# A change to a kernel

A Trainium2 kernel in raw Bass. Each change is traced through the code before it is run; then its result is given, and at the end why.

## The inputs

From the reference program:

~~~python
kernel_name = 'mk_conv_preact_d2_conv_nhwc64_85dc10'
_drawn_inputs = setup_inputs
def setup_inputs(seed: int = 0):
    np.random.seed(seed)
    _w = jnp.asarray
    def _rec_inputs():
        import jax
        import jax.numpy as jnp
        _gk = jax.random.key(seed)
        x = -0.000125 + 0.9999 * jax.random.normal(jax.random.fold_in(_gk, 1), (8, 256, 256, 64), jnp.float32)
        return x
    x = _rec_inputs()
    def _L0_conv_setup():
        import jax, jax.numpy as jnp
        import numpy as np
        MODES = 16
        DIMS = 2
        WIDTH = 64
        key = jax.random.key(seed)
        k1, k2, k3, k4 = jax.random.split(key, 4)
        scale = 1.0 / (np.sqrt(2.0) * WIDTH * WIDTH)
        bound = np.sqrt(1.0 / WIDTH)
        x = jax.random.normal(k1, (8, 256, 256, WIDTH), dtype=jnp.float32)
        conv = scale * jax.random.normal(k2, (2, MODES, MODES, WIDTH, WIDTH), dtype=jnp.float32)
        skip_kernel = jax.random.uniform(k3, (WIDTH, WIDTH), minval=-bound, maxval=bound, dtype=jnp.float32)
        skip_bias = jax.random.uniform(k4, (WIDTH,), minval=-bound, maxval=bound, dtype=jnp.float32)
        return {'x': x, 'conv': conv, 'skip_kernel': skip_kernel, 'skip_bias': skip_bias}
    _L0_conv_all = _L0_conv_setup()
    _L0_conv_in = {k: v for k, v in _L0_conv_all.items() if k in ('conv', 'skip_kernel', 'skip_bias', )}
    del _L0_conv_all
    def _L1_conv_setup():
        import jax, jax.numpy as jnp
        import numpy as np
        def _complex_matmul_2d(a, w):
            wr, wi = (w[..., 0], w[..., 1])
            ar, ai = (jnp.real(a), jnp.imag(a))
            out_r = jnp.einsum('bixy,ioxy->boxy', ar, wr) - jnp.einsum('bixy,ioxy->boxy', ai, wi)
            out_i = jnp.einsum('bixy,ioxy->boxy', ai, wr) + jnp.einsum('bixy,ioxy->boxy', ar, wi)
            return out_r + 1j * out_i
        key = jax.random.key(seed)
        ks = jax.random.split(key, 5)
        B, M, N, C, NM = (16, 256, 256, 64, 32)
        x = jax.random.normal(ks[0], (B, M, N, C), dtype=jnp.float32)
        fw_scale = 1.0 / (C * C) ** 0.5 * 0.5
        fw1 = jax.random.normal(ks[1], (C, C, NM, NM, 2), dtype=jnp.float32) * fw_scale
        fw2 = jax.random.normal(ks[2], (C, C, NM, NM, 2), dtype=jnp.float32) * fw_scale
        W = jax.random.normal(ks[3], (C, C), dtype=jnp.float32) * (1.0 / C ** 0.5)
        b = jnp.zeros((C,), dtype=jnp.float32)
        return {'x': x, 'fw1': fw1, 'fw2': fw2, 'W': W, 'b': b}
    _L1_conv_all = _L1_conv_setup()
    _L1_conv_in = {k: v for k, v in _L1_conv_all.items() if k in ('fw1', 'fw2', 'W', 'b', )}
    del _L1_conv_all
    return {
        "x": x,
        "L0_conv_conv": _L0_conv_in["conv"],
        "L0_conv_skip_kernel": _L0_conv_in["skip_kernel"],
        "L0_conv_skip_bias": _L0_conv_in["skip_bias"],
        "L1_conv_fw1": _L1_conv_in["fw1"],
        "L1_conv_fw2": _L1_conv_in["fw2"],
        "L1_conv_W": _L1_conv_in["W"],
        "L1_conv_b": _L1_conv_in["b"],
    }
def setup_inputs(seed=0):
    import zlib
    import numpy as np
    out = dict(_drawn_inputs(seed))
    spreads = {'L1_conv_b': (0.0, 0.1)}
    factors = {'L0_conv_conv': 200.0, 'L1_conv_fw1': 200.0, 'L1_conv_fw2': 200.0, 'L1_conv_W': 200.0}
    for name, (base, spread) in spreads.items():
        noise = np.random.default_rng([zlib.crc32(name.encode()), seed]).standard_normal(out[name].shape)
        drawn = base * np.exp(spread * noise) if base else spread * noise
        out[name] = jnp.asarray(drawn.astype(out[name].dtype))
    for name, factor in factors.items():
        out[name] = (out[name] * factor).astype(out[name].dtype)
    return out
~~~

## The kernel

This version passes the check below. Parts that the changes do not touch are left out, as marked.

~~~python
from contextlib import ExitStack
import numpy as np
import concourse.bass as bass
from concourse import mybir
F32 = mybir.dt.float32
F16 = mybir.dt.float16
ALU = mybir.AluOpType
ACT = mybir.ActivationFunctionType
AX = mybir.AxisListType
N = 256
C = 64
P = 128
# ... lines 13 to 20 left out
KC = 4
OH = C // 2
class Memory:
    def __init__(self, nc):
        self.nc, self.stack = nc, ExitStack()
    def sb(self, name, shape, dt=F32):
        return self.stack.enter_context(self.nc.sbuf_tensor(name, shape, dt))
    def ps(self, name, shape, dt=F32):
        return self.stack.enter_context(self.nc.psum_tensor(name, shape, dt))
# ... lines 30 to 35 left out
def load_constants(nc, pairs):
    with Memory(nc) as m:
        landed = m.sem("constants_landed")
        with nc.Block() as block:
            @block.sync
            def _(sp):
# ... lines 42 to 44 left out
def pass_1(nc, B, x, modes_x, gram, rows_dft, cols_dft, eye):
    with Memory(nc) as m:
        stage = [[m.sb(f"stage{s}_{i}", [P, CW, C]) for i in range(QUADS)] for s in range(2)]
        parts = [m.sb(f"parts{s}", [P, QUADS, CW, 2 * C], F16) for s in range(2)]
        rows = [m.sb(f"rows{i}", [P, C, P]) for i in range(2)]
        turned = m.sb("rows_turned", [P, P, C])
        modes = m.sb("modes", [P, K1 // 2, 2 * K1])
        row_ps = [m.ps(f"row_ps{i}", [P, ROW_W, C]) for i in range(2)]
        gram_ps = m.ps("gram_ps", [P, 512])
        turn_ps = [m.ps(f"turn_ps{i}", [P, TURN_C, P]) for i in range(2)]
        mode_ps = [m.ps(f"mode_ps{i}", [P, K1 // 4, 2 * K1]) for i in range(2)]
        landed = [[m.sem(f"stage_landed{s}_{i}") for i in range(QUADS)] for s in range(2)]
# ... lines 57 to 80 left out
        def _(sp):
            with sp.Fori(0, B) as b:
                for t in range(STEPS):
                    for i in range(QUADS):
                        hh, blk = divmod(i, 2)
                        sp.wait_ge(low, (b * STEPS + t) * QUADS + i + 1)
                        sp.dma_start(
                            stage[t % 2][i][:, :, :],
                            x[bass.ds(b, 1), hh * P:(hh + 1) * P, blk * P + t * CW:blk * P + (t + 1) * CW, :]
# ... lines 90 to 93 left out
        def _(act):
# ... lines 95 to 106 left out
            def take_turn(b, s):
# ... lines 108 to 111 left out
                nc.scalar.activation(turned[:, :, c:c + TURN_C], turn_ps[0][:, :, :].rearrange("p c n -> p n c"),
# ... lines 113 to 118 left out
            def store_modes(b, last):
                act.wait_ge(modes_taken, 2 * b + 4)
                for q in range(2):
                    dst = modes_x[b:b + 1] if last else modes_x[bass.ds(b, 1), :, :, :, :]
# ... lines 123 to 154 left out
        def _(dve):
# ... lines 156 to 163 left out
            def split(b, t, i):
                dve.wait_ge(high, (b * STEPS + t) * QUADS + i + 1)
                v = parts[t % 2]
                nc.vector.tensor_tensor(v[:, i, :, C:2 * C], stage[t % 2][i][:, :, :], v[:, i, :, 0:C],
                                        ALU.subtract).then_inc(low, 1)
# ... lines 169 to 175 left out
            def take_turn(b, s):
# ... lines 177 to 180 left out
                nc.vector.tensor_copy(turned[:, :, c:c + TURN_C],
                                      turn_ps[1][:, :, :].rearrange("p c n -> p n c")).then_inc(turn_taken[1], 1)
            def take_gram(b):
                dve.wait_ge(parts_used, (b + 1) * STEPS + 2)
                nc.vector.tensor_copy(gram[:, bass.ds(b, 1), :].rearrange("p o c -> p (o c)"),
                                      gram_ps[:, 0:2 * C]).then_inc(gram_taken, 1)
            def take_modes(b):
                dve.wait_ge(modes_ready, 2 * b + 3)
                dve.wait_ge(modes_stored, 32 * b + 1)
                nc.vector.tensor_scalar(modes[:, K1 // 4:, :], mode_ps[1][:, :, :], 1 / 256, None,
                                        ALU.mult).then_inc(modes_taken, 1)
# ... lines 192 to 218 left out
        def _(pe):
            def row_products(b, t, half):
                pe.wait_ge(rows_taken[half], b * STEPS + t + 1)
                v = parts[t % 2]
                n = 0
                for hh in range(HALVES):
                    if half == 0:
                        pe.wait_ge(low, (b * STEPS + t) * QUADS + 2 * (hh + 1) + 2 * QUADS)
                    for p, q in ((0, 0), (0, 1), (1, 0)):
                        for blk in range(2):
                            last = nc.tensor.matmul(
                                row_ps[half][blk * C:(blk + 1) * C, :, :], rows_dft[:, hh, q, :],
                                v[:, 2 * hh + blk, half * ROW_W:(half + 1) * ROW_W, p * C:(p + 1) * C],
# ... lines 232 to 234 left out
            def gram_products(b, t, half):
                if t == 0 and half == 0:
                    pe.wait_ge(gram_taken, b + 1)
                for w in range(half * ROW_W, (half + 1) * ROW_W):
                    for hh in range(HALVES):
                        first = (t, w, hh) == (0, 0, 0)
                        final = (t, w, hh) == (STEPS - 1, CW - 1, HALVES - 1)
                        for blk in range(2):
                            col = parts[t % 2][:, 2 * hh + blk, w, :]
                            last = nc.tensor.matmul(gram_ps[blk * C:(blk + 1) * C, 0:2 * C], col[:, 0:C], col,
                                                    start=first, stop=final)
                if half == 1:
# ... lines 247 to 257 left out
            def columns(b, s):
# ... lines 259 to 261 left out
                for kp in range(s * KP_STEP, (s + 1) * KP_STEP):
# ... lines 263 to 266 left out
                    for blk in range(2):
                        for ri in range(2):
                            at = blk * C + ri * K1 + 2 * kp
                            last = nc.tensor.matmul(mode_ps[i][:, j, :],
                                                    turned[:, at:at + 2, :].rearrange("p k c -> p (k c)"),
# ... lines 272 to 275 left out
            def image(b, parity, lag, last):
                for t in range(STEPS):
                    for half in range(2):
                        row_products(b, t, half)
                        gram_products(b, t, half)
                        s = 2 * t + half
# ... lines 282 to 295 left out
def norm_0(nc, B, gram, apply, modes_x, planes_d, x1_modes, fw, fw_first, w):
    MODES = K0 * K0
    MC = 64
    MB = 32
    XB = 8
    xm = x1_modes
    with Memory(nc) as m:
# ... lines 303 to 310 left out
        A = m.sb("A", [P, B, C])
# ... lines 312 to 315 left out
        S = m.sb("S", [C, 2, K0, B, K0])
# ... lines 317 to 320 left out
        xm_parts = [m.sb(f"xm_parts{i}", [C, 2, 512], F16) for i in range(2)]
        plane_parts = m.sb("plane_parts", [B * K0, 3, 2, K0, C], F16)
        zeros = m.sb("zeros", [B * (K1 - K0), (ROWS - COS_0) * C], F16)
        ps_products = m.ps("ps_products", [P, 512])
        ps_small = m.ps("ps_small", [P, 512])
        ps_mix = [m.ps(f"ps_mix{i}", [P, 512]) for i in range(2)]
        ps_apply = [m.ps(f"ps_apply{i}", [P, 512]) for i in range(2)]
        ps_plane = [m.ps(f"ps_plane{i}", [P, XB, C]) for i in range(2)]
# ... lines 329 to 343 left out
        apply_ready = m.sem("apply_ready")
# ... lines 345 to 355 left out
        zeroed = m.sem("plane_zeroed")
# ... lines 357 to 361 left out
        BANKS = MODES // MB
# ... lines 363 to 372 left out
        def _(sp):
# ... lines 374 to 389 left out
                    for part in range(2):
                        sp.dma_start(planes_d[:, part, g, 0:K0, row:row + K0 - first, :].rearrange("b y k c -> b y (k c)"),
                                     plane_parts[:, plane, part, first:, :].rearrange("p k c -> p (k c)"),
                                     ).then_inc(planes_stored, 16)
            for i in range(2):
                sp.wait_ge(x1_ready[i], B // 2)
            sp.wait_ge(planes_stored, 16 * 8)
            sp.wait_ge(fw_landed, 32)
        @block.gpsimd
# ... lines 399 to 407 stand in the diff
                                   zeros[:, :]).then_inc(zeros_stored, 16)
            for t in range(6):
                pool.wait_ge(plane_taken, 2 * (t + 1))
                high, low = plane_slots(t)
                nc.gpsimd.tensor_tensor(low, planes[t % 2][:, :, :], high, ALU.subtract).then_inc(plane_split, 1)
            pool.wait_ge(zeros_stored, 16 * 4)
        @block.scalar
        def _(act):
            for b in range(B):
                act.dma_start(xm[C:, b, 0:K0, :, :], modes_x[b, :, 0:K0]).then_inc(modes_landed, 16)
            for n in range(2):
# ... lines 419 to 426 left out
                def high(t):
                    nc.scalar.activation(xm_parts[t % 2][:, 0, :], piece(t), ACT.Copy, scale=1 / 16).then_inc(xm_high, 1)
# ... lines 429 to 431 left out
                for t in range(PIECES):
                    act.wait_ge(U_ready, t + 1)
                    nc.scalar.activation(piece(t), ps_apply[t % 2][0:C, :], ACT.Copy).then_inc(U_taken, 1)
# ... lines 435 to 443 left out
        def _(dve):
            count = [0]
            def step(ins):
                count[0] += 1
                ins.then_inc(chain, 1)
                dve.wait_ge(chain, count[0])
            def norm(n, rows):
                dve.wait_ge(means_ready, n + 1)
                step(nc.vector.tensor_copy(means[0:rows, :, :].rearrange("p s b -> p (s b)"), ps_small[0:rows, 0:2 * B]))
                step(nc.vector.tensor_tensor(var[0:rows, :], means[0:rows, 0, :], means[0:rows, 0, :], ALU.mult))
                step(nc.vector.tensor_tensor(var[0:rows, :], means[0:rows, 1, :], var[0:rows, :], ALU.subtract))
                nc.vector.tensor_scalar(var[0:rows, :], var[0:rows, :], 0.0, EPS, ALU.max, ALU.add).then_inc(var_ready, 1)
                dve.wait_ge(std_ready, n + 1)
                step(nc.vector.reciprocal(rstd[0:rows, :], std[0:rows, :]))
                step(nc.vector.tensor_tensor(std[0:rows, :], rstd[0:rows, :], rstd[0:rows, :], ALU.mult))
                step(nc.vector.tensor_tensor(std[0:rows, :], std[0:rows, :], var[0:rows, :], ALU.mult))
                step(nc.vector.tensor_scalar(std[0:rows, :], std[0:rows, :], -0.5, 1.5, ALU.mult, ALU.add))
                step(nc.vector.tensor_tensor(rstd[0:rows, :], rstd[0:rows, :], std[0:rows, :], ALU.mult))
                nc.vector.scalar_tensor_tensor(out=shift[0:rows, :], in0=means[0:rows, 0, :], scalar=-1.0,
                                               in1=rstd[0:rows, :], op0=ALU.mult, op1=ALU.mult).then_inc(shift_ready, 1)
                dve.wait_ge(shift_ready, n + 1)
            dve.wait_ge(products_ready, 1)
            step(nc.vector.tensor_copy(products[:, :, :].rearrange("p b c -> p (b c)"), ps_products[:, 0:B * C]))
            for b in range(B):
                ins = nc.vector.tensor_tensor(scratch[:, b, :], products[:, b, :], w["eye_twice"][:, :], ALU.mult)
            step(ins)
            step(nc.vector.tensor_reduce(sums[:, 1, :], scratch[:, :, :], AX.X, ALU.add))
            step(nc.vector.tensor_scalar(sums[:, 1, :], sums[:, 1, :], 1 / N / N, None, ALU.mult))
            dve.wait_ge(modes_landed, 32 * B)
            nc.vector.tensor_scalar(sums[:, 0, :], xm[:, :, 0, 0, 0], 1 / N, None, ALU.mult).then_inc(sums_ready, 1)
            norm(0, P)
            for b in range(B):
                ins = nc.vector.scalar_tensor_tensor(out=A[:, b, :], in0=w["skip"][:, :], scalar=rstd[:, b:b + 1],
                                                     in1=w["eye_twice"][:, :], op0=ALU.mult, op1=ALU.add)
            ins.then_inc(A_ready, 1)
            for b in range(B):
                for d in range(2):
                    rows = slice(d * C, (d + 1) * C)
                    for r in range(2):
                        src = xm[rows, b, 0:K0, r if d == 0 else 1 - r, 0:K0]
                        dst = mixed_in[rows, :, r, b].rearrange("p (x y) -> p x y", x=K0)
                        nc.vector.tensor_scalar(dst, src, rstd[rows, b:b + 1], -1.0 if (d, r) == (1, 0) else 1.0,
                                                ALU.mult, ALU.mult)
            dve.wait_ge(const_ready, 1)
            step(nc.vector.tensor_scalar(const[:, :], ps_small[0:C, 64:64 + B], w["skip_bias"][:, 0:1], float(N),
                                         ALU.add, ALU.mult))
            for d in range(2):
                rows = slice(d * C, (d + 1) * C)
                ins = nc.vector.scalar_tensor_tensor(out=mixed_in[rows, 0, d, :], in0=shift[rows, :], scalar=float(N),
# ... lines 493 to 506 stand in the diff
            for t in range(BANKS):
                for n in pieces_of(t):
                    dve.wait_ge(xm_high, n + 1)
                    v = xm_parts[n % 2]
                    nc.vector.scalar_tensor_tensor(out=v[:, 1, :], in0=piece(n), scalar=1 / 16, in1=v[:, 0, :],
                                                   op0=ALU.mult, op1=ALU.subtract).then_inc(xm_split, 1)
                dve.wait_ge(mix_ready, t + 1)
                for odd in range(2):
                    v = ps_mix[t % 2][odd * C:(odd + 1) * C, 0:MB * B].rearrange("p (k r b) -> p k r b", r=2, b=B)
                    for r in range(2):
                        for x0 in range(MB // K0):
                            modes = v[:, x0 * K0 // 2:(x0 + 1) * K0 // 2, r, :].rearrange("p k b -> p b k")
                            nc.vector.tensor_copy(S[:, r, t * MB // K0 + x0, :, odd::2], modes)
                            ins = nc.vector.tensor_scalar(S_weighted[:, r, t * MB // K0 + x0, :, odd::2], modes, 2.0, None,
                                                          ALU.mult)
                ins.then_inc(mix_taken, 1)
            dve.wait_ge(mix_taken, BANKS)
            step(nc.vector.tensor_tensor(S[:, 0, 0, :, 0], S[:, 0, 0, :, 0], const[:, :], ALU.add))
# ... lines 525 to 527 left out
            step(nc.vector.tensor_copy(S_weighted[:, :, :, :, 0], S[:, :, :, :, 0]))
            step(nc.vector.tensor_scalar(flat(S_real), flat(S_weighted), 0.5, None, ALU.mult))
            nc.vector.tensor_copy(S_real[:, 0, 0, :, 0], S[:, 0, 0, :, 0])
            step(nc.vector.memset(S_real[:, 1, 0, :, 0], 0.0))
            dve.wait_ge(U_taken, 4 * B)
            for b in range(B):
                for r in range(2):
                    ins = nc.vector.tensor_tensor(xm[0:C, b, 0:K0, r, 0:K0], xm[0:C, b, 0:K0, r, 0:K0],
                                                  S_real[:, r, :, b, :], ALU.add)
            step(ins)
            for b in range(B):
                for r in range(2):
                    ins = nc.vector.scalar_tensor_tensor(out=S_real[:, r, :, b, :], in0=xm[0:C, b, 0:K0, r, 0:K0],
                                                         scalar=2.0, in1=S_real[:, r, :, b, :], op0=ALU.mult,
                                                         op1=ALU.subtract)
            step(ins)
            step(nc.vector.tensor_tensor(flat(S_real), flat(S_real), flat(S_weighted), ALU.mult))
            step(nc.vector.tensor_reduce(cross_sum[:, :], S_real[:, :, :, :, :].rearrange("p r x b y -> p b (r x) y"),
                                         AX.XY, ALU.add))
            dve.wait_ge(square_ready, 1)
            step(nc.vector.tensor_tensor(cross_sum[:, :], cross_sum[:, :], ps_small[0:C, 128:128 + B], ALU.add))
            nc.vector.tensor_scalar(sums[0:C, 0, :], xm[0:C, :, 0, 0, 0], 1 / N, None, ALU.mult).then_inc(sums_ready, 1)
            nc.vector.tensor_scalar(sums[0:C, 1, :], cross_sum[:, :], 1 / N / N, None, ALU.mult).then_inc(sums_ready, 1)
            norm(1, C)
            nc.vector.scalar_tensor_tensor(out=xm[0:C, :, 0, 0, 0], in0=means[0:C, 0, :], scalar=float(-N),
                                           in1=xm[0:C, :, 0, 0, 0], op0=ALU.mult, op1=ALU.add).then_inc(centered, 1)
            dve.wait_ge(centered, 1)
            for b in range(0, B, 2):
                v = xm[0:C, b, :, :, :].rearrange("p x r y -> p (x r y)")
                nc.vector.tensor_scalar(v, v, rstd[0:C, b:b + 1], None, ALU.mult).then_inc(x1_ready[0], 1)
        @block.tensor
        def _(pe):
# ... lines 560 to 564 left out
            nc.tensor.matmul(ps_small[:, 0:2 * B], w["pair_mean"][:, :], sums[:, :, :].rearrange("p s b -> p (s b)"),
                             start=True, stop=True).then_inc(means_ready, 1)
            pe.wait_ge(shift_ready, 1)
            nc.tensor.matmul(ps_small[0:C, 64:64 + B], w["skip"][0:C, :], shift[0:C, :],
                             start=True, stop=True).then_inc(const_ready, 1)
            pe.wait_ge(A_ready, 1)
            for b in range(B):
                last = nc.tensor.matmul(ps_products[0:C, b * C:(b + 1) * C], products[0:C, b, :], A[0:C, b, :],
                                        start=True, stop=True)
            last.then_inc(GA_ready, 1)
# ... lines 575 to 586 stand in the diff
            for t in range(BANKS):
                k = t * MB // MC
                if t * MB % MC == 0:
                    pe.wait_ge(weights_landed[k % 2], 32 * (k // 2 + 1))
                if t >= 2:
                    pe.wait_ge(mix_taken, t - 1)
                for j in range(MB):
                    mode = t * MB + j
                    last = nc.tensor.matmul(ps_mix[t % 2][j % 2 * C:(j % 2 + 1) * C, j // 2 * 2 * B:(j // 2 + 1) * 2 * B],
# ... lines 596 to 623 left out
def mixing_1(nc, B, x1_modes, fw, fw_first, mixed):
    SL = 2
    MG = K1 // 4
# ... lines 627 to 629 left out
    BANKS = 4
    TURN = 8
    with Memory(nc) as m:
# ... lines 633 to 636 left out
        ps = [m.ps(f"mix_ps{i}", [P, MG, 2 * OH]) for i in range(BANKS)]
        landed = [m.sem(f"fw_landed{i}") for i in range(SL)]
        zeroed = m.sem("zeroed")
# ... lines 640 to 657 left out
        def _(sp):
# ... lines 659 to 676 left out
        def _(act):
# ... lines 678 to 695 left out
        def _(pool):
# ... lines 697 to 701 left out
            for i in range(KC):
                nc.gpsimd.memset(blocks[i][0:C, 1, :, :, :], 0.0).then_inc(zeroed, 1)
                place(i)
            nc.gpsimd.memset(zeros[:, :], 0.0).then_inc(zeroed, 1)
            pool.wait_ge(zeroed, KC + 1)
# ... lines 707 to 714 left out
        def _(pe):
            with pe.Fori(0, K1 // TURN) as t:
                for i in range(TURN // KC):
                    for part in range(PASSES):
                        n = i * PASSES + part
                        pe.wait_ge(landed[n % SL], 32 * (t * (TURN // KC * PASSES // SL) + n // SL + 1))
                        for k in range(KC):
                            step = n * KC + k
                            if part == 0:
                                pe.wait_ge(placed_0, t * TURN + i * KC + k + 1)
                                pe.wait_ge(placed_1, t * TURN + i * KC + k + 1)
                                if step < KC:
                                    pe.wait_ge(zeroed, k + 1)
                                    pe.wait_ge(zeroed_1, k + 1)
                            pe.wait_ge(taken, t * (TURN * PASSES) + step + 1)
                            for g in range(MG):
                                for j in range(4):
                                    y = MG * j + g
                                    last = nc.tensor.matmul(
                                        ps[step % BANKS][32 * j:32 * j + R, g, :],
# ... lines 735 to 738 left out
        def quadrants():
            return [slice(32 * j, 32 * j + R) for j in range(4)] if R < 32 else [slice(0, P)]
        @block.vector
        def _(dve):
# ... lines 743 to 752 left out
            for chunk in range(CHUNKS_1):
# ... lines 754 to 757 left out
                for part in range(PASSES):
                    for k in range(KC):
                        step = part * KC + k
                        dve.wait_ge(ready, chunk * CHUNK_STEPS + step + 1)
                        for rows in quadrants():
                            last = nc.vector.tensor_copy(out[i][rows, :, k, part * 2 * OH:(part + 1) * 2 * OH],
                                                         ps[step % BANKS][rows, :, :])
# ... lines 765 to 771 left out
S1 = slice(2, P, 4)
C1_AGAIN = slice(3, P, 4)
C0 = slice(0, P, 8)
S0 = slice(1, P - 8, 8)
C1_FIRST = P - 7
def spread(j, n):
    return slice(j, j + 8 * (n - 1) + 1, 8)
PARTS_IN = 8
def relay_part(nc, D, by_channel, n):
    part = slice(n * C // PARTS_IN, (n + 1) * C // PARTS_IN)
    v = by_channel[:, part, :]
# ... lines 783 to 789 left out
def project_1(nc, B, mixed, planes_d, w, D, by_channel, planes_landed, planes_turned):
    Q = K1 // 4 + 1
    STEP = 3
# ... lines 793 to 796 left out
    with Memory(nc) as m:
# ... lines 798 to 800 left out
        turned = [m.sb(f"turned{i}", [P, STEP, P]) for i in range(2)]
        out = [m.sb(f"project_out{i}", [P, 2, 2, 2, Q, C], F16) for i in range(2)]
        ps_turn = [m.ps(f"ps_turn{i}", [P, STEP, P]) for i in range(2)]
        ps_out = [m.ps(f"ps_out{i}", [P, STEP, 2, C]) for i in range(4)]
# ... lines 805 to 843 left out
        def _(sp):
# ... lines 845 to 854 left out
        def _(pool):
            for b in range(B):
# ... lines 857 to 861 left out
                if 2 <= b < 2 + PARTS_IN // 2:
                    for n in range(2 * (b - 2), 2 * (b - 1)):
                        relay_part(nc, D, by_channel, n).then_inc(planes_turned, 1)
# ... lines 865 to 867 left out
        def _(dve):
            def combine(b):
# ... lines 870 to 873 left out
                for f in range(2):
                    nc.vector.tensor_tensor(T[f][:, :, 0, :], v[:, f, 0, :, :, 0], v[:, f, 1, :, :, 1],
                                            ALU.subtract).then_inc(combined, 1)
                    nc.vector.tensor_tensor(T[f][:, :, 1, :], v[:, f, 0, :, :, 1], v[:, f, 1, :, :, 0],
                                            ALU.add).then_inc(combined, 1)
            def add_up(b):
# ... lines 880 to 882 left out
                for h, op in enumerate((ALU.add, ALU.subtract)):
# ... lines 884 to 892 left out
            for b in range(B):
                for s in range(STEPS):
# ... lines 895 to 897 left out
                    for g in range(2):
                        last = nc.vector.scalar_tensor_tensor(out=low[:, g], in0=ps_out[n % 4][:, :, g, :],
                                                              scalar=PROJECT_SCALE, in1=high[:, g], op0=ALU.mult,
                                                              op1=ALU.subtract)
# ... lines 902 to 907 left out
        def _(pe):
# ... lines 909 to 920 left out
            for n in range(B * STEPS):
# ... lines 922 to 926 left out
                for j in range(STEP):
                    h = (n % STEPS * STEP + j) // Q
                    first = n % STEPS == 0 and j == 0
                    last = nc.tensor.matmul(ps_out[n % 4][:, j, :, :].rearrange("p a c -> p (a c)"),
                                            turned[n % 2][:, j, :], w["project"][:, h, :], start=True, stop=not first)
# ... lines 932 to 936 left out
        def _(act):
            def take_turn(n):
# ... lines 939 to 941 left out
                nc.scalar.activation(turned[n % 2][:, :, :], ps_turn[n % 2][:, :, :], ACT.Copy).then_inc(turn_taken, 1)
# ... lines 943 to 960 left out
WB = 128
BLOCKS = N // WB
COPIES = 7
W2 = 32
UW = 8
UNITS = W2 // UW
CHUNKS = HALVES * N // W2
U = CHUNKS * UNITS
UB = U // BLOCKS
X_SLOTS = 4
Y_SLOTS = 4
GC = 4
GROUPS_2 = C // GC
LAST_TABLES = ("eye", "waves_w", "waves_h1", "waves_h0")
TURN_GROUPS = 2
PARTS_2 = GROUPS_2 // TURN_GROUPS
TILE_SHAPE = [P, WB // UW, C, UW]
def pass_2(nc, B, x, y, apply, planes, w, D, by_channel, planes_landed, planes_turned):
    with Memory(nc) as m:
        high_tile = [m.sb(f"high_tile{t}", TILE_SHAPE, F16) for t in range(BLOCKS)]
        low_tile = [m.sb(f"low_tile{t}", TILE_SHAPE, F16) for t in range(BLOCKS)]
        tile_0 = [m.sb(f"tile_0{t}", TILE_SHAPE, F16) for t in range(BLOCKS)]
        x_in = [m.sb(f"x_in{i}", [P, W2, C]) for i in range(X_SLOTS)]
        turned = [m.sb(f"x_turned{i}", [P, 2, UW // 2, P], F16) for i in range(2)]
        relu = [m.sb(f"relu{i}", [P, UW, C]) for i in range(2)]
# ... lines 986 to 992 stand in the diff
        col_high = m.sem("col_high")
        col_taken = m.sem("col_taken")
        tiles_filled = m.sem("tiles_filled")
        x_landed = [m.sem(f"x_landed{i}") for i in range(X_SLOTS)]
        turn_ready = m.sem("x_turn_ready")
        turn_high = m.sem("x_turn_high")
        turn_split = m.sem("x_turn_split")
        wave_ready = m.sem("wave_ready")
        relu_ready = m.sem("relu_ready")
        y_ready = m.sem("y_ready")
        y_done = m.sem("y_done")
        y_stored = [m.sem(f"y_stored{i}") for i in range(Y_SLOTS)]
        block = m.stack.enter_context(nc.Block())
        def chunk_at(ch):
            return ch // HALVES, ch % HALVES
# ... lines 1008 to 1010 left out
        def group_number(b, t, g):
            return (b * BLOCKS + t) * GROUPS_2 + g
        @block.sync
        def _(sp):
            def load(b, ch):
                wq, hh = chunk_at(ch)
                sp.wait_ge(turn_ready, (b * CHUNKS + ch + 1) * UNITS)
                sp.dma_start(x_in[ch % X_SLOTS][:, :, :],
                             x[bass.ds(b, 1), hh * P:(hh + 1) * P, wq * W2:(wq + 1) * W2, :]
                             .rearrange("o h w c -> h (o w) c")).then_inc(x_landed[ch % X_SLOTS], 16)
            def load_planes(b):
                v = planes[bass.ds(b, 1)].rearrange("o q g y k c -> (o q g y) k c")
                sp.wait_ge(planes_turned, PARTS_2 * b)
                sp.dma_start(D[:, :, :], v).then_inc(planes_landed, 16)
            def fill_tiles(b, t):
                sp.wait_ge(col_taken, group_number(b, t, GROUPS_2 - 1) + 3)
                high, low, zero = high_tile[t], low_tile[t], tile_0[t]
                for dst, src in ((low[C1_AGAIN], high[S1]),
                                 (zero[spread(0, K0)], high[C0]), (zero[spread(1, K0 - 1)], high[S0]),
                                 (zero[spread(2, K0)], low[C0]), (zero[spread(3, K0 - 1)], low[S0]),
                                 (zero[spread(4, K0 - 1)], high[spread(8, K0 - 1)]), (zero[spread(5, K0 - 1)], high[S0])):
                    sp.dma_start(dst, src).then_inc(tiles_filled, 16)
            def image(b, last):
                for ch in range(CHUNKS):
                    wq, hh = chunk_at(ch)
                    sp.wait_ge(y_done, b * U + (ch + 1) * UNITS + 2)
                    sp.dma_start(y[bass.ds(b, 1), hh * P:(hh + 1) * P, wq * W2:(wq + 1) * W2, :]
                                 .rearrange("o h w c -> h (o w) c"),
                                 y_out[ch % Y_SLOTS][:, :, :]).then_inc(y_stored[ch % Y_SLOTS], 16)
                    if ch + X_SLOTS < CHUNKS:
                        load(b, ch + X_SLOTS)
                    elif not last:
                        load(b + 1, ch + X_SLOTS - CHUNKS)
                    if (ch + 1) * UNITS == GROUPS_2:
# ... lines 1045 to 1047 left out
                    if (ch + 1) * UNITS == UB + GROUPS_2 and not last:
                        fill_tiles(b + 1, 0)
            for i in range(Y_SLOTS):
                sp.sem_inc(y_stored[i], 1)
            for n in range(X_SLOTS):
                load(0, n)
            sp.wait_ge(tiles_cleared, BLOCKS)
            fill_tiles(0, 0)
            for b in range(B):
                image(b, b == B - 1)
            for i in range(Y_SLOTS):
                sp.wait_ge(y_stored[i], 16 * B * CHUNKS // Y_SLOTS + 1)
        def columns_of(v, g):
            return v[:, :, g * GC:(g + 1) * GC, :].rearrange("p k c w -> p k (c w)")
        def column_bank(g):
            return ps_col[g % 2][:, :, :, :].rearrange("p k c w -> p k (c w)")
        @block.gpsimd
        def _(pool):
            for t in range(BLOCKS):
                nc.gpsimd.memset(tile_0[t][:, :, :, :], 0.0).then_inc(tiles_cleared, 1)
            for b in range(1, B):
                pool.wait_ge(planes_landed, 16 * (b + 1))
                pool.wait_ge(col_ready, group_number(b - 1, BLOCKS - 1, GROUPS_2 - 1) + 1)
                for n in range(PARTS_2):
                    relay_part(nc, D, by_channel, n).then_inc(planes_turned, 1)
        @block.scalar
        def _(act):
            def columns(b, t, g):
                act.wait_ge(col_ready, group_number(b, t, g) + 1)
                nc.scalar.activation(columns_of(high_tile[t], g), column_bank(g), ACT.Copy, scale=1 / 16).then_inc(col_high, 1)
            def split(b, u):
                act.wait_ge(turn_ready, b * U + u + 1 + X_SLOTS * UNITS)
                act.wait_ge(y_ready, b * U + u + 1)
                nc.scalar.activation(turned[u % 2][:, 0, :, :], ps_turn[u % 2][:, :, :], ACT.Copy).then_inc(turn_high, 1)
            def image(b, last):
                for u in range(U):
                    if u + 1 < U:
                        split(b, u + 1)
                    elif not last:
                        split(b + 1, 0)
                    act.wait_ge(wave_ready, b * U + u + 1)
                    act.wait_ge(y_done, b * U + u + 1)
                    nc.scalar.activation(relu[u % 2][:, :, :], ps_wave[u % 2][:, :, :].rearrange("p c w -> p w c"), ACT.Relu,
                                         scale=1 / 16).then_inc(relu_ready, 1)
                    if group_of(u):
                        ahead, t, g = group_of(u)
                        if not ahead:
                            columns(b, t, g)
                        elif not last:
                            columns(b + 1, t, g)
            act.sem_inc(relu_ready, 2)
            for g in range(GROUPS_2):
                columns(0, 0, g)
            split(0, 0)
            for b in range(B):
                image(b, b == B - 1)
        @block.vector
        def _(dve):
            dve.sem_inc(col_taken, 2)
            dve.sem_inc(turn_split, 2)
            dve.sem_inc(y_done, 2)
            def columns(b, t, g):
                dve.wait_ge(col_high, group_number(b, t, g) + 1)
                nc.vector.scalar_tensor_tensor(out=columns_of(low_tile[t], g), in0=column_bank(g),
                                               scalar=1 / 16, in1=columns_of(high_tile[t], g),
                                               op0=ALU.mult, op1=ALU.subtract).then_inc(col_taken, 1)
            def split(b, u):
                dve.wait_ge(turn_high, b * U + u + 1)
                v = turned[u % 2]
                nc.vector.tensor_tensor(v[:, 1, :, :], ps_turn[u % 2][:, :, :], v[:, 0, :, :],
                                        ALU.subtract).then_inc(turn_split, 1)
            def image(b, last):
                for u in range(U):
                    if u + 1 < U:
                        split(b, u + 1)
                    elif not last:
                        split(b + 1, 0)
                    ch, j = divmod(u, UNITS)
                    if group_of(u):
                        ahead, t, g = group_of(u)
                        if not ahead:
                            columns(b, t, g)
                        elif not last:
                            columns(b + 1, t, g)
                    if j == 0:
# ... lines 1133 to 1142 stand in the diff
            for b in range(B):
                image(b, b == B - 1)
        @block.tensor
        def _(pe):
            pe.sem_inc(turn_ready, X_SLOTS * UNITS)
            pe.sem_inc(y_ready, 2)
            def turn(b, u):
                ch, j = divmod(u, UNITS)
                if j == 0:
                    pe.wait_ge(x_landed[ch % X_SLOTS], 16 * (b * (CHUNKS // X_SLOTS) + ch // X_SLOTS + 1))
                pe.wait_ge(turn_split, b * U + u + 1)
                for k in range(UW // 2):
                    at = j * UW + 2 * k
                    last = nc.tensor.transpose(ps_turn[u % 2][:, k, :], x_in[ch % X_SLOTS][:, at:at + 2, :]
                                               .rearrange("p w c -> p (w c)"), w["eye"][:, :])
                last.then_inc(turn_ready, 1)
            def columns(b, t, g):
                pe.wait_ge(col_taken, group_number(b, t, g) + 1)
                if t == 0 and g % TURN_GROUPS == 0:
                    pe.wait_ge(planes_turned, PARTS_2 * b + g // TURN_GROUPS + 1)
                for c in range(GC):
                    for q in range(2):
                        last = nc.tensor.matmul(ps_col[g % 2][:, :, c, :], by_channel[:, g * GC + c, :],
                                                w["waves_w"][:, q, t * WB:(t + 1) * WB], start=(q == 0), stop=(q == 1))
                last.then_inc(col_ready, 1)
            def image(b, last):
                for u in range(U):
                    ch, j = divmod(u, UNITS)
                    wq, hh = chunk_at(ch)
                    t = u // UB
                    w0 = wq * W2 + j * UW - t * WB
                    high, low, zero = (v[t][:, w0 // UW, :, :] for v in (high_tile, low_tile, tile_0))
                    if u + 1 < U:
                        turn(b, u + 1)
                    elif not last:
                        turn(b + 1, 0)
                    if u % UB == 0:
                        pe.wait_ge(tiles_filled, 16 * COPIES * (b * BLOCKS + t + 1))
                    pe.wait_ge(relu_ready, b * U + u + 1)
                    for q, v in enumerate((high, low)):
                        mm = nc.tensor.matmul(ps_wave[u % 2][:, :, :], w["waves_h1"][:, hh, q, :], v,
# ... lines 1184 to 1190 stand in the diff
                            columns(b, tt, g)
                        elif not last:
                            columns(b + 1, tt, g)
# ... lines 1194 to 1203 stand in the diff
            turn(0, 0)
            for b in range(B):
                image(b, b == B - 1)
def dft_constants():
    def parts(a):
        hi = a.astype(np.float16)
        return np.stack([hi, (a - hi).astype(np.float16)], -2)
    def angle(n, k):
        return 2 * np.pi * ((n[:, None] * k[None, :]) % N) / N
# ... lines 1213 to 1233 left out
    t["waves_h1"] = e
# ... lines 1235 to 1239 left out
    t["waves_h0"] = e
# ... lines 1241 to 1250 left out
def prepare(nc, w):
    with Memory(nc) as m:
        done = m.sem("prepared")
        block = m.stack.enter_context(nc.Block())
        @block.vector
        def _(dve):
            project, re, im = w["project"], slice(0, C), slice(C, 2 * C)
            nc.vector.memset(project[:, :, :], 0.0).then_inc(done, 1)
            nc.vector.tensor_scalar(w["bias_n"][:, :], w["bias"][:, :], N / PROJECT_SCALE, None, ALU.mult).then_inc(done, 1)
            dve.wait_ge(done, 2)
            for h, rows, cols in ((0, re, re), (0, im, im), (1, im, re)):
                nc.vector.tensor_tensor(project[rows, h, cols], w["W"][rows, :], w["eye"][rows, rows],
                                        ALU.add).then_inc(done, 1)
            dve.wait_ge(done, 5)
            nc.vector.tensor_scalar(project[re, 1, im], project[re, 0, re], -1.0, None, ALU.mult).then_inc(done, 1)
def two_fourier_layers(nc, x, conv, skip_kernel, skip_bias, fw1, fw2, W, bias, y, tables):
    B = x.shape[0]
    scratch = {}
    for name, shape, dt in (("modes_x", (B, C, K1, 2, K1), F32), ("planes", (B, 2, 2, K1, ROWS, C), F16),
# ... lines 1270 to 1276 stand in the diff
        early = m.stack.enter_context(ExitStack())
        first = early.enter_context(Memory(nc))
        for name, t in tables.items():
            if name not in LAST_TABLES:
                w[name] = first.sb(f"c_{name}", list(t.shape), t.dtype)
        loads = [(w[name][:], tables[name]) for name in tables]
        for name, shape in (("skip", [P, C]), ("skip_bias", [C, 1])):
            w[name] = first.sb(f"w_{name}", shape)
        for d in range(2):
# ... lines 1286 to 1294 left out
        with Memory(nc) as mm:
            x1_modes = mm.sb("x1_modes", [P, B, K1, 2, K1])
            fw_first = mm.sb("fw_first", [P, OH, KC, 2 * K1])
            norm_0(nc, B, gram, apply, scratch["modes_x"], scratch["planes"], x1_modes, (fw1, fw2), fw_first, w)
            mixing_1(nc, B, x1_modes, (fw1, fw2), fw_first, scratch["mixed"])
        early.close()
        relayed = (m.sb("planes_in", [P, ROWS, C], F16), m.sb("by_channel", [P, C, P], F16),
                   m.sem("planes_landed"), m.sem("planes_turned"))
        project_1(nc, B, scratch["mixed"], scratch["planes"], w, *relayed)
        pass_2(nc, B, x, y, apply, scratch["planes"], w, *relayed)
# ... lines 1305 to 1320 left out
~~~

## The check

Each version is built for the chip and then run in the instruction-level simulator with its race detector on. The run must end, and the outputs must be finite and agree with the reference within bounds. A version can fail by a data race, a semaphore race, a deadlock, NaN or inf, wrong values, a read of memory that it has not written, or a refusal by the build. The simulator fills memory that was never written with NaN and refuses most reads of bytes that still belong to an earlier tile.

## Change 1, to the kernel above

~~~diff
--- before.py
+++ after.py
@@ -399,9 +399,6 @@
         def _(pool):
             nc.gpsimd.memset(zeros[:, :], 0.0).then_inc(zeroed, 1)
             pool.wait_ge(zeroed, 1)
-            for d, other in ((slice(0, C), 1), (slice(C, P), 0)):
-                nc.gpsimd.memset(apply[d, :, :, :, other], 0.0).then_inc(zeroed, 1)
-            pool.wait_ge(zeroed, 3)
             for part in range(2):
                 for g in range(2):
                     pool.dma_start(planes_d[:, part, g, K0:K1, COS_0:ROWS, :].rearrange("b y k c -> b y (k c)"),
@@ -493,14 +490,9 @@
                                                      in1=mixed_in[rows, 0, d, :], op0=ALU.mult, op1=ALU.add)
                 step(ins)
             dve.sem_inc(input_ready, 1)
-            halves = [slice(0, C), slice(C, P)]
-            for j, d in enumerate(halves):
-                ins = nc.vector.tensor_scalar(apply[d, :, 0, :, j], A[d, :, :], 16.0, None, ALU.mult)
-            step(ins)
-            for j, d in enumerate(halves):
-                nc.vector.scalar_tensor_tensor(out=apply[d, :, 1, :, j], in0=A[d, :, :], scalar=16.0,
-                                               in1=apply[d, :, 0, :, j], op0=ALU.mult,
-                                               op1=ALU.subtract).then_inc(apply_ready, 1)
+            step(nc.vector.tensor_scalar(apply[:, :, 0, :], A[:, :, :], 16.0, None, ALU.mult))
+            nc.vector.scalar_tensor_tensor(out=apply[:, :, 1, :], in0=A[:, :, :], scalar=16.0, in1=apply[:, :, 0, :],
+                                           op0=ALU.mult, op1=ALU.subtract).then_inc(apply_ready, 1)
             dve.wait_ge(GA_ready, 1)
             nc.vector.tensor_tensor(scratch[0:C, :, :].rearrange("p b c -> p (b c)"), ps_products[0:C, 0:B * C],
                                     A[0:C, :, :].rearrange("p b c -> p (b c)"), ALU.mult).then_inc(AGA_ready, 1)
@@ -575,12 +567,12 @@
             def apply_to_modes(t):
                 b = t // 4
                 if t == 0:
-                    pe.wait_ge(apply_ready, 2)
+                    pe.wait_ge(apply_ready, 1)
                 if t >= 2:
                     pe.wait_ge(U_taken, t - 1)
                 pe.wait_ge(xm_split, t + 1)
                 for n, (p, q) in enumerate(((0, 0), (0, 1), (1, 0))):
-                    last = nc.tensor.matmul(ps_apply[t % 2][0:C, :], apply[0:C, b, q, :, 0], xm_parts[t % 2][:, p, :],
+                    last = nc.tensor.matmul(ps_apply[t % 2][0:C, :], apply[0:C, b, q, :], xm_parts[t % 2][:, p, :],
                                             start=(n == 0), stop=(n == 2))
                 last.then_inc(U_ready, 1)
             pe.wait_ge(input_ready, 1)
@@ -986,7 +978,7 @@
         y_out = [m.sb(f"y_out{i}", [P, W2, C]) for i in range(Y_SLOTS)]
         ps_col = [m.ps(f"ps_col{i}", [P, WB // UW, GC, UW]) for i in range(2)]
         ps_turn = [m.ps(f"ps_xt{i}", [P, UW // 2, P]) for i in range(2)]
-        ps_y = [m.ps(f"ps_y{i}", [P, C, UW]) for i in range(2)]
+        ps_y = m.ps("ps_y", [P, 2, 2, UW // 2, C])
         ps_wave = [m.ps(f"ps_wave{i}", [P, C, UW]) for i in range(2)]
         tiles_cleared = m.sem("tiles_cleared")
         col_ready = m.sem("col_ready")
@@ -1133,10 +1125,11 @@
                         dve.wait_ge(y_stored[ch % Y_SLOTS], b * (16 * CHUNKS // Y_SLOTS) + 16 * (ch // Y_SLOTS) + 1)
                     dve.wait_ge(relu_ready, b * U + u + 3)
                     dve.wait_ge(y_ready, b * U + u + 3)
-                    nc.vector.scalar_tensor_tensor(out=y_out[ch % Y_SLOTS][:, j * UW:(j + 1) * UW, :],
-                                                   in0=ps_y[u % 2][:, :, :].rearrange("p c w -> p w c"), scalar=1 / 16,
-                                                   in1=relu[u % 2][:, :, :],
-                                                   op0=ALU.mult, op1=ALU.add).then_inc(y_done, 1)
+                    for e in range(2):
+                        last = nc.vector.scalar_tensor_tensor(out=y_out[ch % Y_SLOTS][:, j * UW + e:(j + 1) * UW:2, :],
+                                                              in0=ps_y[:, e, u % 2, :, :], scalar=1 / 16,
+                                                              in1=relu[u % 2][:, e::2, :], op0=ALU.mult, op1=ALU.add)
+                    last.then_inc(y_done, 1)
             for g in range(GROUPS_2):
                 columns(0, 0, g)
             split(0, 0)
@@ -1184,7 +1177,9 @@
                                               start=(q == 0), stop=(q == 1))
                     mm.then_inc(wave_ready, 1)
                     pe.wait_ge(y_done, b * U + u + 1)
-                    nc.tensor.matmul(ps_y[u % 2][:, :, :], w["waves_h0"][:, hh, :], zero, start=True, stop=False)
+                    for e in range(2):
+                        nc.tensor.matmul(ps_y[:, e, u % 2, :, :].rearrange("p k c -> p c k"), w["waves_h0"][:, hh, :],
+                                         zero[:, :, e::2], start=True, stop=False)
                     if group_of(u):
                         ahead, tt, g = group_of(u)
                         if not ahead:
@@ -1194,10 +1189,11 @@
                     pe.wait_ge(turn_split, b * U + u + 3)
                     for k in range(UW // 2):
                         for n, (p, q) in enumerate(((0, 0), (0, 1), (1, 0))):
-                            mm = nc.tensor.matmul(
-                                ps_y[u % 2][:, :, 2 * k:2 * k + 2], turned[u % 2][:, p, k, :],
-                                apply[:, bass.ds(b, 1), q, :, :].rearrange("p o c w -> p (o c) w"),
-                                start=False, stop=(n == 2 and k == UW // 2 - 1))
+                            for e in range(2):
+                                half = slice(e * C, (e + 1) * C)
+                                mm = nc.tensor.matmul(ps_y[:, e, u % 2, k, :], turned[u % 2][half, p, k, :],
+                                                      apply[half, b, q, :], start=False,
+                                                      stop=(n == 2 and k == UW // 2 - 1))
                     mm.then_inc(y_ready, 1)
             for g in range(GROUPS_2):
                 columns(0, 0, g)
@@ -1270,7 +1266,7 @@
                             ("mixed", (2, B, 2, K1 // 8 + 1, K1, 8, 2 * C), F32)):
         scratch[name] = nc.dram_tensor(name, shape, dt, kind="Internal").ap()
     with Memory(nc) as m:
-        apply = m.sb("apply", [P, B, 2, C, 2], F16)
+        apply = m.sb("apply", [P, B, 2, C], F16)
         w = {name: m.sb(f"c_{name}", list(tables[name].shape), tables[name].dtype) for name in LAST_TABLES}
         for name, shape in (("W", [P, C]), ("project", [P, 2, 2 * C]), ("bias", [1, C]), ("bias_n", [1, C])):
             w[name] = m.sb(f"w_{name}", shape)
~~~

### Trace

1. Hunks in order.
- norm_0 gpsimd: drops two memsets of `apply` and `pool.wait_ge(zeroed, 3)`.
- norm_0 vector: `apply` high/low parts built by two full-height instructions; `apply_ready` rises by 1, not 2.
- norm_0 tensor: wait on `apply_ready` 1; stationary operand `apply[0:C, b, q, :]`.
- pass_2 PSUM: `ps_y` becomes one tensor `[P, 2, 2, UW // 2, C]`.
- pass_2 vector: two instructions per unit, by pixel parity `e`, result kept in `last`, then `y_done`.
- pass_2 tensor: the zero-tile product in two halves; the apply products as K=64 row tiles.
- two_fourier_layers: `apply` is `[P, B, 2, C]`.

2. Removed gpsimd memsets. Do the new `apply` bytes all have a writer? `apply[:, :, 0, :]` and `apply[:, :, 1, :]` cover all 128 partitions, both parts, all B and C. The first sits inside `step(...)`, so `chain` is awaited before the second reads it. The memset of `zeros` keeps its own `pool.wait_ge(zeroed, 1)` before the DMAs. Every byte has a writer.

3. `apply_ready`. One increment, one printed wait at 1. The wait at `t == 0` precedes the first read of `apply[0:C, b, q, :]`, and the increment is on the last of the two writers. The shape is [64, 64] against a moving [64, 512], as the output `ps_apply[t % 2][0:C, :]` needs. Agreed.

4. Do the parity indices give the right pixels? `x_in[:, at:at + 2, :]` is transposed as `(w c)`, so pixel `at + e` lies on partitions 64e to 64e+63. The product of `turned[half, p, k, :]` [64, 128] with `apply[half, b, q, :]` [64, 64] goes to `ps_y[:, e, u % 2, k, :]`, pixel 2k+e. The vector side writes `y_out` at `j * UW + e` step 2 and adds `relu[:, e::2, :]`, each [P, 4, 64]. The zero product writes `p c k`, [P, 64, 4], from `zero[:, :, e::2]`, [P, 64, 4]. Values match.

5. PSUM layout. `ps_y` is 2·2·4·64 = 1024 fp32, 4096 bytes, two banks, the same total as before. Bank index is `e`; each bank now holds both `u % 2` slots, 1024 bytes each. The two row tiles write different banks, which respects the rule of the Trainium skill ("PSUM — Partial Sum Buffer") that different row tiles may not write one bank at once. The `start=True` product on bank `e` clears that bank's written-bits for the other slot too; unit u-1's matmuls have all been issued before it, and matmuls complete in program order, so no open group loses its bits.

6. Can TensorE write the bank that VectorE is reading? For unit u+1 the wait is `y_done >= b*U + u + 2`; with the preset 2 that means u units finished, so units up to u-1. Unit u may still be read. `turn_split` does not help: VectorE issues `split(b, u + 1)` before the read of unit u, and TensorE's wait before the unit u+1 apply products covers only that split. `relu_ready` comes from ScalarE. So the zero product of unit u+1 and the read of unit u are unordered in one bank, at different bytes. TensorE first does four transposes and two 512-column products, so an overlap in time is possible, not certain. This is a real hazard on the chip (bank collision); whether it is met depends on timing or on how fine the detector is.

7. Vector code, names. The enclosing function is `def image(b, last):`. Its body is `for u in range(U):` with `elif not last: split(b + 1, 0)` and `elif not last: columns(b + 1, t, g)`. The added line is `last = nc.vector.scalar_tensor_tensor(...)`. Does it rebind the parameter? It does: same function, no inner `def`. At b=0, u=0, `last` is False; after the first unit it is an instruction object. Such an object, with its `then_inc`, is truthy unless it defines otherwise, and no printed line suggests that. From u=1 on, `not last` is False on VectorE.

8. What is then missing? B = 8, `GROUPS_2` = 16, `U` = 16·4 = 64, `BLOCKS` = 2. For b=0 VectorE emits no `columns(1, 0, g)` (short of one at u=0) and at u=63 no `split(1, 0)`. The other engines keep their own `last`: TensorE uses the name `mm` in `image`, ScalarE assigns nothing, so both still emit the b+1 work.

9. Semaphore count for `col_taken`. Preset 2, plus 16 groups of (0,0), plus 16 of (0,1): 34. TensorE's `columns(1, 0, g)` waits for `32 + g + 1`: g=0 needs 33, g=1 needs 34, g=2 needs 35. Could VectorE supply 35 later? Its next `columns` call is in image 1, after it has passed every unit of image 0, each needing `y_ready` from TensorE. `group_of` is left out, but SP's `fill_tiles(b + 1, 0)` at `(ch + 1) * UNITS == UB + GROUPS_2`, that is after unit 47, waits for `group_number(1, 0, 15) + 3` = 50, so the ahead groups belong before the end of image 0.

10. The stall. TensorE stops at g=2 within image 0; ScalarE stops at `col_ready` for that group; VectorE runs to the unit whose `y_ready` never comes; SP waits on `y_done`. No one can move. Even had the ahead groups been elsewhere, SP would wait at 50 with the counter at 34 and `y_stored` would stop. The cycle closes on every schedule.

11. Remaining places. `e` and `half` collide with nothing in `image` on TensorE, which computes `hh` and `t` separately. Row tiles at partitions 0 and 64 are legal start partitions. `mm.then_inc(y_ready, 1)` sits on the last matmul, and matmuls complete in order. VectorE reads one PSUM input per instruction, the other from SBUF. `apply` shrinks, so space is no concern.

12. Weighing. Two faults: the shared banks of step 6, a possible overlap from unit 1 onwards that could be reported as a bank conflict; and the rebound `last`, which drops VectorE's look-ahead work in every image but the final one and is certain. The conflict would occur earlier if flagged, but depends on timing. The forecast is that the kernel hangs in pass_2 during image 0, with a bank race as the main alternative.

Verdict before the run: it deadlocks (chance of passing: 4 in 100).

### Result

The version failed with a data race.

~~~text
PsumBankConflict: PSUM bank conflict (core 0): DVE READ(ps_y) and the earlier PE WRITE(ps_y) both use PSUM bank 4, partitions 0-31, and nothing orders them: the earlier instruction is PE instruction #9600 and engine DVE is only synchronized with PE instructions through #9593.
Prior Instruction I-17220 :  PE Matmult wait:S[y_done]>=2 out=[dt.float32@ps_y_set+256:[[1024, 128], [1, 64], [64, 4]]] in=[dt.float16@tile_00_set+512:[[8192, 128], [2, 256]], dt.float16@c_waves_h0_set:[[256, 128], [1, 128]]] start_tensor_calc=True stop_tensor_calc=False tile_size=(128, 128) tile_position=(0, 0) 
Current Instruction I-13570 : DVE TensorScalarPtr wait:S[y_ready]>=3 out=[dt.float32@y_out0_set:[[2048, 128], [128, 4], [1, 64]]] in=[dt.float32@ps_y_set:[[1024, 128], [1, 256]], 0.0625, dt.float32@relu0_set:[[512, 128], [128, 4], [1, 64]]] op0=AluOpType.mult reverse0=False op1=AluOpType.add reverse1=False apply_transpose=False is_tensor_scalar_addr=False is_scalar_tensor_tensor=True is_tensor_tensor_scan=False negate_second_output=False 
~~~

## Trying a fix

Step 6: `I-17220`, the unit 1 zero product, waits only for `y_done>=2`; `I-13570` reads unit 0 of `ps_y` in bank 4. With PSUM full, unit u needs `b * U + u + 2`. Step 7's rebound `last` also needs its own name.

~~~diff
--- before.py
+++ after.py
@@ -1127,8 +1127,8 @@
                     dve.wait_ge(y_ready, b * U + u + 3)
                     for e in range(2):
-                        last = nc.vector.scalar_tensor_tensor(out=y_out[ch % Y_SLOTS][:, j * UW + e:(j + 1) * UW:2, :],
-                                                              in0=ps_y[:, e, u % 2, :, :], scalar=1 / 16,
-                                                              in1=relu[u % 2][:, e::2, :], op0=ALU.mult, op1=ALU.add)
-                    last.then_inc(y_done, 1)
+                        ins = nc.vector.scalar_tensor_tensor(out=y_out[ch % Y_SLOTS][:, j * UW + e:(j + 1) * UW:2, :],
+                                                             in0=ps_y[:, e, u % 2, :, :], scalar=1 / 16,
+                                                             in1=relu[u % 2][:, e::2, :], op0=ALU.mult, op1=ALU.add)
+                    ins.then_inc(y_done, 1)
             for g in range(GROUPS_2):
                 columns(0, 0, g)
@@ -1177,5 +1177,5 @@
                                               start=(q == 0), stop=(q == 1))
                     mm.then_inc(wave_ready, 1)
-                    pe.wait_ge(y_done, b * U + u + 1)
+                    pe.wait_ge(y_done, b * U + u + 2)
                     for e in range(2):
                         nc.tensor.matmul(ps_y[:, e, u % 2, :, :].rearrange("p k c -> p c k"), w["waves_h0"][:, hh, :],
~~~

The preset 2 plus u finished units orders every read of unit u-1 before the zero product of unit u. That read needs only TensorE work issued earlier, the turn of unit u included, so the stronger wait closes no cycle. The new name keeps the look-ahead splits and columns, so `col_taken` reaches 50. The remaining risk is a left-out line or the row tiles' order, which the first fault may have hidden. Chance of passing: 88 in 100.

The patched version passed the check.

The run confirms that the two edits together pass the check; neither was tested alone, and the patched version was not run on a chip. The `+ 2` wait cures the fault by supplying the missing order. It gives up the overlap of unit u's zero and `apply` products, and the `columns` between them, with VectorE's read of unit u-1. That `col_taken` reaches 50 in time rests on the left-out `group_of`, so it was a guess.

## Why change 1 failed

The Trainium skill's page "PSUM — Partial Sum Buffer" has two engines kept apart by bank × quadrant, whatever the bytes. Before the change, `ps_y[u % 2]` gave each slot its own bank, so the wait of `+ 1` was enough. On a chip, an overlap raises `PSUM_COLLISION` and mostly gives the reader wrong data. The order permitted one; how often it would happen was not run.

The trace in hindsight. Step 6 found the exact pair. Step 12 went wrong: it ranked the pair below the hang because it "depends on timing". The check runs a race detector, and its message rests on "nothing orders them"; it names no overlap in time. The order is already missing at unit 1 of the first image, before the missing look-ahead work can stop an engine.

Steps 7 to 9 count correctly: `col_taken` holds 34 where `columns(1, 0, 2)` needs 35. The rebound `last` is in the failing code, and the patched version renames it `ins`. Step 10's stall follows from these waits, with the place of the ahead groups left to `group_of`. It was not run, since the detector stopped the run first.

To carry over. When two ping-pong PSUM slots are merged into one tensor, work out the bank of each slot and recount the reuse wait with its preset. An unordered pair of accesses by two different engines in one bank × quadrant is a failure by itself under this race detector, and ranks ahead of a hang that comes later.
